# A change to a kernel

A Trainium2 kernel in raw Bass. Each change is traced through the code before it is run; then its result is given, and at the end why.

## The inputs

From the reference program:

~~~python
kernel_name = 'mk_conv_preact_d4_conv_nchw16_r2_52a106'
~~~

The reference program's inputs, by name, type and shape:

~~~text
x: float32 [8, 16, 64, 64]
L0_conv_W: float32 [4, 4, 48, 48, 3, 3]
L0_conv_b: float32 [4, 4, 48]
L1_conv_weight: float32 [16, 16, 3, 3]
L2_conv_base_weight: float32 [16, 16, 9, 9]
L2_conv_spline_weight: float32 [16, 16, 9, 9, 8]
L2_conv_spline_scaler: float32 [16, 16, 9, 9]
L2_conv_bias_weight: float32 [16]
L3_conv_combinator: float32 [16, 144]
L3_conv_bias: float32 [16]
~~~

## The kernel

This version passes the check below. Parts that the changes do not touch are left out, as marked.

~~~python
from contextlib import ExitStack
import numpy as np
import concourse.bass as bass
from concourse import mybir
P = 128
C = 16
WD = 64
HT = 64
PIX = 512
B = 8
K3 = 3
NG = 3
KC = K3 * C
TAPS = 9
TRIPLE = 3
HALO = 2 * C
YI = 8
YB = 8
BASES = 8
# ... lines 20 to 25 left out
PAIRS = 5
RQ = 16
RX = 32
RW = RX + 1
TS = RQ * RW
EVEN = (RQ + 1) * RW
PATCH = EVEN + TS
HOFF = EVEN
SEG = 1 + EVEN + TS
# ... lines 35 to 42 stand in the diff
SLOTS_1 = 3
SSLOT = 2 * SEG + 1
TOP = 1 + EVEN
RIGHT, UP, DOWN = range(3)
GN_EPS = 1e-5
class Cell:
    def __init__(self, k, n_in, outs):
        self.k, self.n_in, self.outs = k, n_in, outs
        self.m = len(outs)
        self.kind = f"{n_in}{self.m}"
        self.pieces = 2 if self.kind == "33" else 1
# ... lines 54 to 60 stand in the diff
        for row in range(4):
            k = col * 4 + row
            n_in = 1 if col == 0 else 2 if row in (0, 3) else 3
            outs = []
            if col < 3:
                outs.append((RIGHT, k + 4, 0))
            elif row == 3:
                outs.append((RIGHT, None, 0))
            if row > 0 and col < 3:
                outs.append((UP, k + 3, 1))
            if row < 3:
                outs.append((DOWN, k + 1, 0 if col == 0 else 1 if row == 2 else 2))
            cells.append(Cell(k, n_in, outs))
    return cells
ROW_AT = (0, EVEN, RW)
def shifted(seg, s, dx):
    x = s + dx - 1
    return seg[x % 2] + 1 + (x - x % 2) // 2
def terms(kind, h, s):
    todo = []
    if kind == "33":
        own, rest = (-1, LEAD), (2 * LEAD - 1, 3 * LEAD)
        for dx in range(K3):
            at = shifted(own, s, dx)
            todo += [(0, at, P, dx * 96), (1, at, P, dx * 96), (0, at, P, 288 + dx * 96)]
    if kind == "13":
        rest = (h * HOFF - 1, SEG + h * HOFF)
    if kind in ("33", "13"):
        first = 576 if kind == "33" else 0
# ... lines 90 to 96 stand in the diff
            for dx in range(2):
                at, tile = ROW_AT[h + dy] + dx, ((1 - dx) * 2 + 1 - dy) if n == 2 else ((2 - dy) * 2 + 1 - dx)
                todo += [(0, at, P, tile * P), (1, at, P, tile * P), (0, at, P, (2 * n + tile) * P)]
    if kind == "12":
        for dy in range(2):
            for dx in range(2):
                todo.append((1, ROW_AT[h + dy] + dx, P, ((1 - dx) * 2 + 1 - dy) * P))
            todo.append((0, ROW_AT[h + dy] + 1, P, (4 + 1 - dy) * P))
    if kind == "31":
        for dy in range(3):
            for dx in range(2):
                todo.append((1, PATCH + ROW_AT[dy] + dx, P, (12 + (2 - dy) * 2 + 1 - dx) * P))
            todo.append((0, PATCH + ROW_AT[dy] + 1, P, (18 + 2 - dy) * P))
    return todo
COPIES = {"33": [(1, 2 * LEAD, 2 * LEAD, 2 * LEAD), (0, 2 * LEAD, 3 * LEAD, LEAD - 1),
                 (0, 3 * LEAD + 1, 2 * LEAD, LEAD - 1)],
          "13": [(1, 0, 0, 2 * SEG), (0, 0, SEG, SEG - 1), (0, SEG + 1, 0, SEG - 1)],
          "12": [(1, 0, 0, PATCH), (0, 1, 0, PATCH - 1)],
          "31": [(1, PATCH, PATCH, PATCH), (0, PATCH + 1, PATCH, PATCH - 1)],
          "22": [], "21": []}
COLUMNS = {"33": 4 * LEAD, "13": 2 * SEG, "12": PATCH, "22": PATCH, "21": PATCH, "31": 2 * PATCH}
OWN_COLUMNS = {"33": 2 * LEAD, "31": PATCH}
W_AT = {5: 0, 9: 0, 6: 1056, 10: 1056, 1: 2112, 2: 2592, 13: 3072,
        4: 5760, 8: 5760, 7: 6784, 11: 6784, 0: 7808, 3: 7808, 14: 5760, 12: 8576, 15: 8576}
WA_SIZE = 8576 + 12 * P
W2_SIZE = 2 * (FEATS + PAIRS) * 2 * P
CLEARS = [(0, 1536), (1536, 3072), (3072, 4416), (4416, 5760), (5760, W2_SIZE)]
L3_AT = W2_SIZE
def build(nc, x, l0w, l0b, l1w, l2base, l2spline, l2scale, l2bias, l3w, l3bias, consts, out):
    F32, F32R = mybir.dt.float32, mybir.dt.float32r
    ALU, ACT = mybir.AluOpType, mybir.ActivationFunctionType
# ... lines 128 to 140 stand in the diff
        columns = 288 if cell.m == 3 else 512
        if cell.kind == "31":
            TP[cell.k] = [nc.dram_tensor(f"taps{cell.k}{g}", (2, 2, n, C, 2, columns), F32, kind="Internal").ap()
                          for g, n in (("a", 2), ("b", 1))]
        else:
            shape = (2, 4, cell.n_in, C, columns) if cell.m == 3 else (2, 2, cell.n_in, C, 2, columns)
            TP[cell.k] = [nc.dram_tensor(f"taps{cell.k}", shape, F32, kind="Internal").ap()]
    TPK = nc.dram_tensor("taps_kan", (2, 2, KC, FEATS * 4 * C), F32, kind="Internal").ap()
    pieces_before, chunks_before, stores_before = [0], [0], [4]
    for cell in cells:
        stores_before.append(stores_before[-1] + cell.stores)
        for b in range(B):
# ... lines 153 to 158 stand in the diff
        s = piece_step(i)
        return chunks_before[s] + cells[s // B].chunks * (i - pieces_before[s] + 1) // cells[s // B].pieces
    TURN_STEPS = {(k, 2): f"cell{k + 2}" for k in range(NC - 2)}
    TURN_STEPS.update({(5, 5): "circular", (9, 5): "conv", (10, 5): "kan"})
    TURNS = ["cell0", "cell1"] + [TURN_STEPS[step] for step in sorted(TURN_STEPS)]
    TURN_AT = {name: n + 1 for n, name in enumerate(TURNS)}
    tp_after, total = {}, 0
    for name in TURNS:
        if name == "kan":
            total += 16 * 4
        elif name.startswith("cell"):
# ... lines 170 to 176 left out
    EVENT_AT = {event: n + 2 for n, event in enumerate(EVENTS)}
    ctx = ExitStack()
    with ctx:
        def sb(name, shape, dt=F32):
            return ctx.enter_context(nc.sbuf_tensor(name, shape, dt))
# ... lines 182 to 188 stand in the diff
        W3 = sb("W3", [P, 2, 4, P], F32R)
        KS = sb("KS", [P, 1782])
        RAW = [sb(f"RAW{i}", [NG * C, NG * C * 9]) for i in range(2)]
        RAW_ONE = [sb(f"RAW_ONE{i}", [C, C * 9]) for i in range(2)]
        KAN = sb("KAN", [P, FEATS * K3, KC])
        OT = sb("OT", [4 * C, 2, RQ, WD])
        G = sb("G", [P, P])
        CB = sb("CB", [P, CB_COLUMNS])
        IDF = sb("IDF", [NG * C, NG * C])
        BN_IN = sb("BN_IN", [NG * C, C])
        BN_REP = sb("BN_REP", [NG * C, YI, C])
        BIAS = sb("BIAS", [P, NC])
        OB_IN = sb("OB_IN", [2, C])
        OB_REP = sb("OB_REP", [2, YI, C])
        OB = sb("OB", [P, 2])
        STATS = sb("STATS", [P, B, 6])
        MV = sb("MV", [P, B, 2])
        GM = sb("GM", [P, B, 2])
        NV = sb("NV", [P, B])
        VE = sb("VE", [P, B])
# ... lines 209 to 211 left out
        TWOS = sb("TWOS", [P, 1])
        NHALF = sb("NHALF", [P, B])
        RS = sb("RS", [P, B])
        NBI = sb("NBI", [P, B])
        EDGE = sb("EDGE", [P, 4, BASES])
        EDGE_HI = sb("EDGE_HI", [P, BASES], F32R)
# ... lines 218 to 225 stand in the diff
        F1 = F[:, :].rearrange("p (s a f) -> p s a f", s=SLOTS_F, a=2)[:, :, :, PATCH + 3:PATCH + 3 + 2 * TS]
        KAN_FLAT = KAN[:, :, :].rearrange("p q k -> p (q k)")
        NS1 = [KAN_FLAT[:, r * TS:(r + 1) * TS] for r in range(2)]
        NS = [KS[:, r * TS:(r + 1) * TS] for r in range(2)]
        SILU = KS[:, 2 * TS:3 * TS]
        NS3 = KAN_FLAT[:, 0:TS]
        FQ = F[:, 0:24 * TS].rearrange("p (s a f) -> p s a f", s=12, a=2)
        FS = WX[:, 0:4 * TS].rearrange("p (s a f) -> p s a f", s=2, a=2)
        UA = [flat[:, (4 + 4 * i) * TS:(8 + 4 * i) * TS] for i in range(2)]
        WW = flat[:, 12 * TS:16 * TS]
        U2 = [flat[:, (16 + 4 * i) * TS:(20 + 4 * i) * TS] for i in range(2)]
        W2SQ = flat[:, 24 * TS:28 * TS]
        L3S = [WA[:, L3_AT:L3_AT + 4 * TS].rearrange("p (q a f) -> p q a f", q=2, a=2)]
        L3S += [F[:, 4 * i * TS:4 * (i + 1) * TS].rearrange("p (q a f) -> p q a f", q=2, a=2) for i in range(2)]
        W2 = WA[:, 0:W2_SIZE]
# ... lines 241 to 246 left out
        def halo_tile(t):
            return feature(FEATS + t)
# ... lines 249 to 266 left out
        pool_const = sem("pool_const")
        bias_rep = sem("bias_rep")
        bias_done = sem("bias_done")
        bias_ready = sem("bias_ready")
        st_clear = sem("st_clear")
# ... lines 272 to 277 stand in the diff
        image_stored = [sem(f"image_stored{b}") for b in range(B)]
        image_loaded = [sem(f"image_loaded{q}") for q in range(SLOTS_K)]
# ... lines 280 to 286 left out
        norm_ready = sem("norm_ready")
        xn_ready = sem("xn_ready")
# ... lines 289 to 294 stand in the diff
        turned = sem("turned")
        turned_hi = sem("turned_hi")
# ... lines 297 to 310 left out
        halo_rows = [sem(f"halo_rows{r}") for r in range(KAN_SETS + 1)]
        out_staged = sem("out_staged")
# ... lines 313 to 390 stand in the diff
            if name in ("circular", "conv"):
                return C, 720, 1, K3, 144, KC, KC
            cell = cells[int(name[4:])]
            if cell.m == 3:
                return cell.n_in * C, 720, 0, 9, 80, C, KC
            if cell.m == 2:
                return cell.n_in * C, 800, 1, K3, 160, HALO, 3 * HALO
            return cell.n_in * C, 720, 1, K3, 144, KC, KC
        def taps_view(name, part):
            rows, size, skip, n, step, first, run = taps_shape(name)
            every = WT[0:rows, part, 0:size].rearrange("p (n f) -> p n f", f=step)
            return every[:, skip:skip + n, first:first + run]
        def turned_view(name):
            rows, _, _, n, _, _, run = taps_shape(name)
            return TR_BANK[0:rows, 0:n * run].rearrange("p (n f) -> p n f", f=run)
        def tap_stores(name):
# ... lines 407 to 413 left out
            for part in range(2):
                for v in range(4):
                    first = 0
                    for tp in TP[cell.k]:
# ... lines 418 to 423 left out
                        elif cell.m == 2:
                            r, s = divmod(v, 2)
                            src = WT[rows, part, 0:800].bitcast(F32).rearrange("p (y f) -> p y f", y=5)
                            yield (tp[part, r, :, :, s].rearrange("g c (t f) -> (g c) t f", t=4),
                                   src[:, r:r + 4, s * HALO:(s + 4) * HALO])
                        else:
                            r, s = divmod(v, 2)
                            src = WT[rows, part, 0:720].bitcast(F32).rearrange("p (x f) -> p x f", x=5)
                            yield (tp[part, r, :, :, s].rearrange("g c (t f) -> (g c) t f", t=4),
                                   src[:, s:s + 4, r * C:(r + 8) * C])
        def cell_spread(cell):
            def to(rows, at, n, t=None):
                dst = WA[rows, W_AT[cell.k] + at:W_AT[cell.k] + at + n].bitcast(F32)
                return dst if t is None else dst.rearrange("p (t f) -> p t f", t=t)
            low, high, every = slice(0, 4 * C), slice(4 * C, P), slice(0, P)
            taps = TP[cell.k][0]
# ... lines 440 to 446 stand in the diff
                yield to(low, at + 288, 192), taps[1, :, g, :, 96:288]
                yield to(high, at + 288, 96), taps[1, :, g, :, 0:96]
            elif cell.kind == "22":
                for part in range(2):
                    src = taps[part].rearrange("r g c s (t f) -> (r g c s) t f", t=4)
                    for dx in range(2):
                        yield to(every, (part * 2 + dx) * 2 * P, 2 * P, 4), src[:, :, dx * 2 * HALO:(dx + 1) * 2 * HALO]
            elif cell.kind == "12":
                hi, lo = (taps[part].rearrange("r g c s (t f) -> (r g c s) t f", t=4) for part in range(2))
                for dx in range(2):
                    for rows in (low, high):
                        yield to(rows, dx * 2 * P, 2 * P, 4), hi[:, :, dx * 2 * HALO:(dx + 1) * 2 * HALO]
                for dx, rows in enumerate((low, high)):
                    yield to(rows, 4 * P, 2 * P, 4), lo[:, :, dx * 2 * HALO:(dx + 1) * 2 * HALO]
# ... lines 461 to 485 left out
        def halo_weights(part, t, dx):
            return 4 * FEATS * P + ((part * PAIRS + t) * 2 + dx) * P
        def order_at(t):
            return t // 2 + (0 if t % 2 == 0 else PAIRS)
        def kan_spread(what):
            def blocks(first, n):
                return W2[:, first:first + n * 4 * 4 * C].bitcast(F32).rearrange("p (u f) -> p u f", f=4 * C)
            for part in range(2):
                for s in range(2):
                    src = TPK[part, s].rearrange("p (u f) -> p u f", f=C)
                    if what == part:
                        for y in range(4):
                            first, last = max(y - 1, 0), min(y + 1, 3)
                            rows = slice(s * 4 * C + first * C, s * 4 * C + (last + 1) * C)
                            ky = first - y + 1
                            yield (blocks(own_tile(part, 0, 0), FEATS)[rows, :, y * C:(y + 1) * C],
                                   src[ky * C:(ky + last - first + 1) * C])
                    if what == 2:
                        for odd in range(2):
                            n = PAIRS - odd
                            for side in range(2):
                                row, y = odd * 4 * C + side * HALO + s * C, 3 * side
                                yield (blocks(halo_weights(part, 0, 0), n)[row:row + C, :, y * C:(y + 1) * C],
                                       src[2 * side * C:(2 * side + 1) * C, odd * 4 * PAIRS:(odd * PAIRS + n) * 4])
# ... lines 510 to 517 stand in the diff
            for cell in cells[par::2]:
                n += dma_total(cell_spread(cell))
# ... lines 520 to 522 left out
        def used(b, what):
            return b * PER + ("group0", "silu", "group1", "halo").index(what) + 1
        def image_halos(own, halo, wrap):
            for side, y in enumerate((3, 0)):
                for s in range(2):
                    src = own[s * 4 * C + y * C:s * 4 * C + (y + 1) * C].bitcast(F32)
                    dst = halo[side * HALO + s * C:side * HALO + (s + 1) * C].bitcast(F32)
                    if side == 0:
                        yield dst[:, :, RW:TS], src[:, :, 0:TS - RW]
# ... lines 532 to 545 left out
        def _(sp):
            xv = x.rearrange("b c (q r) w -> b r c q w", r=4)
            for b in range(B):
                for y in range(2):
                    rows = b % 2 * 4 * C + y * C
                    sp.dma_start(XROW[rows:rows + C, b // 2], xv[b, y]).then_inc(x_loaded[b // 2], 16)
            def load_taps(k):
                sp.dma_start(RAW[k % 2][:, :], l0w[k // 4, k % 4].rearrange("o i k d -> o (i k d)"))\
                  .then_inc(raw_loaded[k % 2], 16)
            sp.dma_start(RAW_ONE[0][:, :], l1w.rearrange("o i k d -> o (i k d)")).then_inc(single_loaded, 16)
            sp.dma_start(RAW_ONE[1][:, :], l3w).then_inc(single_loaded, 16)
            sp.wait_ge(turned, TURN_AT["cell0"])
            load_taps(2)
            def l1_halos(j):
                z = j % SLOTS_1
                sp.wait_ge(l1_lo, j + 1)
                for dst, src in image_halos(F1[:, z, :, 0:TS], F1[:, z, :, TS:2 * TS], True):
# ... lines 563 to 571 stand in the diff
                for dst, src in input_loads(s):
                    sp.dma_start(dst, src).then_inc(image_loaded[q], 16)
                if b == 4 and k + 3 < NC:
                    sp.wait_ge(turned, TURN_AT[f"cell{k + 1}"])
# ... lines 576 to 580 left out
            def feature_halo(t, done):
                own, halo = feature(t), halo_tile(t // 2)
                first = t % 2 * 4 * C
                for dst, src in image_halos(own, halo[first:first + 4 * C], False):
                    sp.dma_start(dst, src).then_inc(done, 16)
            def l3_halos(b):
                slot = l3_slot(b)
                sp.wait_ge(l3_lo, b + 1)
                for dst, src in image_halos(slot[:, 0], slot[:, 1], False):
                    sp.dma_start(dst, src).then_inc(l3_halo[max(0, b - B + 3)], 16)
            sp.wait_ge(edge_done, 1)
            sp.wait_ge(l3_clear, 1)
            for b in range(B):
                if b:
                    sp.wait_ge(tile_used, used(b - 1, "halo"))
                for g in range(KAN_SETS):
                    sp.wait_ge(feat_lo, KAN_SETS * b + g + 1)
                    for t in range(GROUP * g, GROUP * (g + 1)):
                        feature_halo(t, halo_rows[g])
                    if g == 0:
                        sp.wait_ge(silu_lo, b + 1)
# ... lines 602 to 605 left out
            sp.wait_ge(l3_clear, 2)
            l3_halos(B - 2)
            l3_halos(B - 1)
            for b in range(B - 3, B):
                sp.wait_ge(out_staged, b + 1)
                for dst, src in list(out_dmas(b))[0:2]:
                    sp.dma_start(dst, src).then_inc(stored[b % 2], 16)
            for b in range(B - 2, B):
                sp.wait_ge(stored[b % 2], sync_stores(b))
        @block.gpsimd
        def _(pool):
            xv = x.rearrange("b c (q r) w -> b r c q w", r=4)
            for b in range(B):
                for y in range(2, 4):
                    rows = b % 2 * 4 * C + y * C
                    pool.dma_start(XROW[rows:rows + C, b // 2], xv[b, y]).then_inc(x_loaded_pool[b // 2], 16)
            pool.memset(TWOS[:, :], 2.0)
            pool.memset(NHALF[:, :], -0.5).then_inc(pool_const, 1)
            pool.wait_ge(pool_const, 1)
            def norm(par, images, n):
                pool.wait_ge(nv_ready, n)
                pool.tensor_tensor(RS[:, images], VE[:, par], NHALF[:, par], ALU.pow).then_inc(pool_norm, 1)
# ... lines 628 to 632 left out
            def clear_taps(name):
                n = TURN_AT[name]
                before = TURNS[n - 2]
                if before in ("circular", "conv"):
                    loaded, to = (w1_loaded, W1) if before == "circular" else (w3_loaded, W3)
                    pool.wait_ge(loaded, dma_total(single_spread(to)))
                pool.wait_ge(tp_stored, tp_after[before])
# ... lines 640 to 645 left out
            def spread_cell(k, b, parts):
                if b == 0:
                    pool.wait_ge(tp_stored, tp_after[f"cell{k}"])
                dmas = list(cell_spread(cells[k]))
                for dst, src in dmas[share(len(dmas), b, parts):share(len(dmas), b + 1, parts)]:
                    pool.dma_start(dst, src).then_inc(w_loaded[k % 2], 16)
            def spread_single(name, b):
                to, loaded = (W1, w1_loaded) if name == "circular" else (W3, w3_loaded)
# ... lines 654 to 656 left out
                dmas = list(single_spread(to))
                for dst, src in dmas[share(len(dmas), b, 3):share(len(dmas), b + 1, 3)]:
                    pool.dma_start(dst, src).then_inc(loaded, 16)
# ... lines 660 to 706 left out
            def clear_w2(n):
                first, last = CLEARS[n]
                pool.memset(W2[:, first:last].bitcast(F32), 0.0).then_inc(w2_clear, 1)
            def spread_kan(what, b, parts):
# ... lines 711 to 713 left out
                dmas = list(kan_spread(what))
                for dst, src in dmas[share(len(dmas), b, parts):share(len(dmas), b + 1, parts)]:
# ... lines 716 to 718 left out
            spread_cell(0, 0, 1)
            store_taps("cell1")
# ... lines 721 to 727 stand in the diff
                if b == 0 and k:
                    pool.wait_ge(out_done, chunks_before[s])
# ... lines 730 to 744 left out
                if k == 5 and b == 6:
                    kan_mask(range(4))
# ... lines 747 to 753 stand in the diff
                    if at <= s < at + 3:
                        spread_single(name, s - at)
# ... lines 756 to 780 left out
            for r in range(2):
                last = pool.memset(KS[:, r * TS:(r + 1) * TS], 0.0)
# ... lines 783 to 789 stand in the diff
            pool.wait_ge(edge_ready, 1)
            pool.wait_ge(l1_done, B)
            pool.wait_ge(tp_stored, tp_after[TURNS[-1]])
            pool.wait_ge(w3_loaded, dma_total(single_spread(W3)))
            pool.wait_ge(norm_ready, EVENT_AT[1, B - 2])
            n = 0
            for t in range(PAIRS - 1):
                tile = halo_tile(t).rearrange("p a (y w) -> p a y w", w=RW)
                for side in range(2):
                    for odd in range(2):
                        rows = slice(odd * 4 * C, (odd + 1) * 4 * C)
                        for part, value in enumerate((EDGE_HI[:, :].bitcast(F32), EDGE[:, 3, :])):
                            const = value[rows, 2 * t + odd:2 * t + odd + 1].broadcast_to([4 * C, RW])
                            pool.tensor_copy(tile[rows, part, side * (RQ - 1)], const).then_inc(edge_step, 1)
# ... lines 804 to 810 stand in the diff
                pool.wait_ge(out_staged, b + 1)
                for dst, src in dmas:
# ... lines 813 to 816 left out
                    out_part(b - 1, out_dmas(b - 1))
            norm_event(2, B - 2)
# ... lines 819 to 825 stand in the diff
            for b in range(B - 3, B):
                out_part(b, list(out_dmas(b))[2:4])
# ... lines 828 to 830 left out
        def _(act):
# ... lines 832 to 849 left out
                    last = normalise(wide(dst)[rows, :, s:s + RX], pixels(X[rows, b]), b, rows)
                return last
# ... lines 852 to 858 stand in the diff
            def evacuate(s, chunks):
                k, b = divmod(s, B)
                cell = cells[k]
                to = staged(s)[0:cell.rows]
                for c in chunks:
                    n = chunks_before[s] + c
                    at = 1 + (c // 2 * HOFF + c % 2 * (SEG + 1) if cell.m == 3 else c * HOFF)
                    act.wait_ge(out_done, n + 1)
                    act.activation(wide(to[:, at:at + TS])[:, :, 0:RX], pixels(RING_BANK[n % SLOTS_O][0:cell.rows, :]),
                                   ACT.Relu, bias=BIAS[0:cell.rows, k:k + 1]).then_inc(evac_done, 1)
            def l1_rows(j):
# ... lines 870 to 874 left out
                for s in range(2):
                    rows = slice(s * 4 * C, (s + 1) * 4 * C)
                    to, source = (RX, 0) if s == 0 else (0, RX - 1)
# ... lines 878 to 882 left out
                act.activation(F1[:, z, 0, 0:TS], ns, ACT.Copy).then_inc(l1_hi, 1)
# ... lines 884 to 893 left out
            for b in range(B):
# ... lines 895 to 897 left out
                normalise(wide(XS[:, b % 3, 1:1 + TS])[:, :, 0:RX], pixels(X[:, b]), b).then_inc(xn_ready, 1)
            act.wait_ge(bias_ready, 1)
            split_hi(0, 0)
            for s in range(STEPS):
# ... lines 902 to 908 left out
                elif s >= SLOTS_S:
                    act.wait_ge(added[0], (s - SLOTS_S) % B + 1)
                half = (cell.chunks + 1) // 2
# ... lines 912 to 961 left out
            act.wait_ge(lo_ready, TOTP)
# ... lines 963 to 993 left out
            for b in range(B - 3, B):
                if b == B - 2:
                    act.wait_ge(l3_clear, 2)
                l3_rows(b)
        @block.vector
        def _(dve):
# ... lines 1000 to 1006 stand in the diff
                nc.vector.tensor_tensor(taps_view(name, 1), turned_view(name), taps_view(name, 0).bitcast(F32),
                                        ALU.subtract).then_inc(turned_lo, 1)
# ... lines 1009 to 1098 left out
            def split_lo(s):
                cell = cells[s // B]
                for h in range(cell.pieces):
                    slot = (pieces_before[s] + h) % SLOTS_F
                    dve.wait_ge(hi_ready, pieces_before[s] + h + 1)
                    own = OWN_COLUMNS.get(cell.kind)
                    lo, raw, hi = piece_view(s, h, 1), raw_view(s, h), piece_view(s, h, 0).bitcast(F32)
                    if own is None:
                        last = nc.vector.tensor_tensor(lo, raw, hi, ALU.subtract)
                    elif cell.kind == "33":
                        nc.vector.tensor_tensor(lo[:, 0:2], raw[:, 0:2], hi[:, 0:2], ALU.subtract)
                        last = nc.vector.tensor_tensor(lo[0:4 * C, 2:4], raw[0:4 * C, 2:4], hi[0:4 * C, 2:4],
                                                       ALU.subtract)
                    else:
# ... lines 1113 to 1118 stand in the diff
                    last.then_inc(lo_ready, 1)
            def l1_split_lo(j):
                dve.wait_ge(l1_hi, j + 1)
                z = j % SLOTS_1
                nc.vector.tensor_tensor(F1[:, z, 1, 0:TS], NS1[j % 2], F1[:, z, 0, 0:TS].bitcast(F32), ALU.subtract)\
# ... lines 1124 to 1130 left out
            for s in range(STEPS):
# ... lines 1132 to 1136 left out
                if k == NC - 1:
                    dve.wait_ge(evac_done, chunks_before[s + 1])
                    nc.vector.tensor_tensor(pixels(X[:, b]), pixels(X[:, b]),
                                            wide(staged(s)[:, 1:1 + TS])[:, :, 0:RX], ALU.add).then_inc(added[0], 1)
# ... lines 1141 to 1157 left out
            def update(b):
                dve.wait_ge(tile_used, used(b, "halo"))
                nc.vector.scalar_tensor_tensor(X[:, b], OUT_BANK[b % 2][:, :], OB[:, 0:1], X[:, b], ALU.add, ALU.add)\
                    .then_inc(added[2], 1)
                dve.wait_ge(added[2], b + 1)
                image_stats(2, b)
# ... lines 1164 to 1167 left out
            def last_update(b):
# ... lines 1169 to 1173 left out
                for s in range(2):
                    rows = slice(s * 4 * C, (s + 1) * 4 * C)
                    last = nc.vector.scalar_tensor_tensor(
# ... lines 1177 to 1221 left out
            update(B - 2)
# ... lines 1223 to 1226 left out
            update(B - 1)
            tail(2, B - 1)
            last_update(B - 3)
            l3_split_lo(B - 1)
            last_update(B - 2)
            last_update(B - 1)
# ... lines 1233 to 1238 stand in the diff
                pe.wait_ge(nv_ready, max(1, n - 2))
                pe.wait_ge(turned_lo, len(TURNS))
# ... lines 1241 to 1243 left out
            def turn(name):
# ... lines 1245 to 1248 left out
                if name == "kan":
                    pe.wait_ge(kan_ready, 2)
                    for t in range(FEATS):
                        for dx in range(K3):
                            last = nc.tensor.matmul(view[:, order_at(t), (2 - dx) * C:(3 - dx) * C],
                                                    KAN[:, t * K3 + dx, :], REP, start=True, stop=True)
                elif name in ("circular", "conv"):
                    pe.wait_ge(single_loaded, 32)
                    raw = RAW_ONE[0][:, :].rearrange("o (c t) -> o t c", t=TAPS) if name == "circular" \
# ... lines 1258 to 1263 left out
                else:
# ... lines 1265 to 1267 left out
                    raw = RAW[k % 2][:, :].rearrange("o (i t) -> o t i", t=TAPS)
                    groups = [g for g, _, _ in cell.outs]
                    step = groups[1] - groups[0] if cell.m > 1 else 1
                    pick = IDF[:, :].rearrange("o (g c) -> o g c", c=C)[:, groups[0]:groups[-1] + 1:step]
                    for q in range(TAPS):
                        ky, kx = divmod(q, K3)
                        if cell.m == 3:
                            to = view.rearrange("p (x o) f -> p x o f", o=3)[:, kx, :, (2 - ky) * C:(3 - ky) * C]
                        elif cell.m == 2:
                            to = view[:, 2 - ky, (2 - kx) * HALO:(3 - kx) * HALO]
                        else:
                            to = view[:, 2 - kx, (2 - ky) * C:(3 - ky) * C]
                        last = nc.tensor.matmul(to, raw[:, q, 0:cell.n_in * C], pick, start=True, stop=True)
                last.then_inc(turned, 1)
            PRODUCTS = ((0, 0), (0, 1), (1, 0))
            def products(bank, todo, open_, close):
                todo = [(weights[wp], moving[fp]) for weights, moving in todo for wp, fp in PRODUCTS]
# ... lines 1285 to 1288 left out
            def at_shift(tile, rows, dx):
                return [wide(tile[0:rows, part])[:, :, dx:dx + RX] for part in range(2)]
            def cell_step(s):
# ... lines 1292 to 1296 left out
                for p in range(cell.pieces):
                    i = pieces_before[s] + p
                    pe.wait_ge(hi_ready, i + 1)
                    pe.wait_ge(lo_ready, i + 1)
                    for c in range(per_piece):
# ... lines 1302 to 1306 left out
                        todo = terms(cell.kind, h, parity)
                        for j, (part, at, rows, tile) in enumerate(todo):
                            first = W_AT[k] + tile
                            last = nc.tensor.matmul(bank, WA[0:rows, first:first + cell.rows],
                                                    wide(FP[0:rows, i % SLOTS_F, part, at:at + TS])[:, :, 0:RX],
                                                    start=j == 0, stop=j == len(todo) - 1)
                        last.then_inc(out_done, 1)
# ... lines 1314 to 1320 stand in the diff
                z = j % SLOTS_1
                pe.wait_ge(l1_lo, j + 1)
# ... lines 1323 to 1325 left out
                single_step(OUT_BANK[j % 2], W1, F1[:, z, :, 0:TS], F1[:, z, :, TS:2 * TS]).then_inc(l1_done, 1)
# ... lines 1327 to 1336 left out
            for s in range(STEPS):
# ... lines 1338 to 1341 left out
                if k == NC - 1:
                    if b == 0:
                        pe.wait_ge(w1_loaded, dma_total(single_spread(W1)))
# ... lines 1345 to 1357 left out
            pe.wait_ge(w3_loaded, dma_total(single_spread(W3)))
            pe.wait_ge(edge_done, 1)
# ... lines 1360 to 1368 stand in the diff
                pe.wait_ge(l3_lo, b + 1)
                pe.wait_ge(l3_halo[z], 4 * 16 * (b + 1 if z == 0 else 1))
                if b >= 2:
                    pe.wait_ge(out_staged, b - 1)
                single_step(LAST_BANK[b % 2], W3, l3_slot(b)[:, 0], l3_slot(b)[:, 1]).then_inc(l3_done, 1)
            for b in range(B):
# ... lines 1375 to 1377 left out
                for g in range(KAN_SETS):
                    pe.wait_ge(feat_hi, KAN_SETS * b + g + 1)
                    pe.wait_ge(feat_lo, KAN_SETS * b + g + 1)
                    todo = [(own_weights(t, dx), at_shift(feature(t), P, dx))
                            for t in range(GROUP * g, GROUP * (g + 1)) for dx in range(2)]
                    products(bank, todo, g == 0, False).then_inc(tile_used, 1)
                    if g == 0:
# ... lines 1385 to 1388 left out
                        todo = [(own_weights(BASES, dx), at_shift(feature(BASES), P, dx)) for dx in range(2)]
                        products(bank, todo, False, False).then_inc(tile_used, 1)
# ... lines 1391 to 1399 left out
                halo_step(bank, PAIRS - 1, True).then_inc(tile_used, 1)
# ... lines 1401 to 1412 left out
    at = P + NG * C
# ... lines 1414 to 1430 left out
    rows = np.arange(3 * HALO)
# ... lines 1432 to 1436 left out
def kernel(**inputs):
# ... lines 1438 to 1441 left out
    for name in _INS:
        a = np.ascontiguousarray(inputs[name])
        arrays[f"in_{name}"] = a
        args.append(nc.dram_tensor(f"in_{name}", a.shape, mybir.dt.from_np(a.dtype), kind="ExternalInput").ap())
    consts = shape_constants()
    arrays["in_consts"] = consts
    args.append(nc.dram_tensor("in_consts", consts.shape, mybir.dt.float32, kind="ExternalInput").ap())
# ... lines 1449 to 1452 left out
~~~

## The check

Each version is built for the chip and then run in the instruction-level simulator with its race detector on. The run must end, and the outputs must be finite and agree with the reference within bounds. A version can fail by a data race, a semaphore race, a deadlock, NaN or inf, wrong values, a read of memory that it has not written, or a refusal by the build. The simulator fills memory that was never written with NaN and refuses most reads of bytes that still belong to an earlier tile. The race detector takes semaphore waits and drains, with what follows from them, as order. Queue order serves between TensorE's matmuls and transposes, except in the row-tile case below; on another engine it does not order a compute instruction's write after an earlier compute instruction's read, whatever the distance. It also counts as data races, when nothing orders them, two engines on one PSUM bank and 32-partition quadrant, reads included; two matmuls from different row tiles of one tiling mode into one bank and quadrant; and two Pool instructions in which different Q7 cores both read or both write the same 16 partitions, the cores being counted from each operand's start partition. A wait on an engine's compute instruction covers its earlier compute instructions. Most reads of SBUF or PSUM bytes last written under another tensor's name are refused, padding included.

## Change 1, to the kernel above

~~~diff
--- before.py
+++ after.py
@@ -35,8 +35,7 @@
 LEAD = 1 + TS
 HALF = B // 2
 PIECE = 2 * SEG
-KSLOT = 4 * SEG
-SLOTS_K = 2
+SLOTS_K = 4
 SLOTS_F = 3
 SLOTS_S = 3
 SLOTS_O = 4
@@ -54,7 +53,8 @@
         self.chunks = {3: 4, 2: 2, 1: 1}[self.m]
         self.rows = 6 * C if self.m == 3 else P
         self.in_rows = 4 * C if n_in == 1 else P
-        self.stores = 0 if outs[0][1] is None else 3 if self.m == 3 else 4
+        self.stores = 0 if outs[0][1] is None else 1 if self.m == 3 else 4
+        self.halves = 2 if self.kind == "33" else 1
 def lattice():
     cells = []
     for col in range(4):
@@ -90,7 +90,7 @@
         for dx in range(K3):
             todo.append((1, shifted(rest, s, dx), P, first + dx * 96))
         todo.append((0, shifted(rest, s, 1), P, first + 288))
-        todo.append((0, shifted(rest, s, 2), 4 * C, first + 384))
+        todo.append((0, shifted(rest, s, 2), P, first + 384))
     if kind in ("22", "21", "31"):
         n = 2 if kind == "22" else 3
         for dy in range(n):
@@ -128,13 +128,13 @@
     cells = lattice()
     NC = len(cells)
     STEPS = NC * B
-    tile_row, n_rows = {}, 0
-    for cell in reversed(cells):
-        for t, n in enumerate((min(cell.n_in, 2), cell.n_in - 2)):
-            if n > 0:
-                tile_row[cell.k, t] = n_rows
-                n_rows += B * 2 * n * C
-    LAT = nc.dram_tensor("lattice", (n_rows + 2 * B * HALO, 2 * SEG), F32, kind="Internal").ap()
+    first_row, source_of, n_rows = {None: 0}, {(0, 0): (None, 0)}, B * HALO
+    for cell in cells:
+        first_row[cell.k] = n_rows
+        n_rows += B * cell.m * HALO
+        for o, (_, target, g) in enumerate(cell.outs):
+            source_of[target, g] = (cell.k, o)
+    LAT = nc.dram_tensor("lattice", (n_rows, 2 * SEG), F32, kind="Internal").ap()
     LATS = LAT.rearrange("x (s f) -> (x s) f", s=2)
     TP = {}
     for cell in cells:
@@ -153,6 +153,14 @@
             pieces_before.append(pieces_before[-1] + cell.pieces)
             chunks_before.append(chunks_before[-1] + cell.chunks)
     TOTP, TOTCH = pieces_before[-1], chunks_before[-1]
+    halves_before, copied_before, last_user, user = [0], [0], [], {}
+    for s in range(STEPS):
+        cell = cells[s // B]
+        halves = [(halves_before[s] + i) % SLOTS_K for i in range(cell.halves)]
+        last_user.append(max((user[q] for q in halves if q in user), default=None))
+        user.update((q, s) for q in halves)
+        halves_before.append(halves_before[s] + cell.halves)
+        copied_before.append(copied_before[s] + (cell.pieces if COPIES[cell.kind] else 0))
     def piece_step(i):
         return max(s for s in range(STEPS) if pieces_before[s] <= i)
     def chunks_to(i):
@@ -182,7 +190,7 @@
         def sem(name):
             return ctx.enter_context(nc.semaphore(name))
         X = sb("X", [P, B, PIX])
-        S = sb("S", [P, SLOTS_K * KSLOT + SLOTS_S * SSLOT])
+        S = sb("S", [P, SLOTS_K * PIECE + SLOTS_S * SSLOT])
         F = sb("F", [P, SLOTS_F * 2 * PIECE], F32R)
         WA = sb("WA", [P, WA_SIZE], F32R)
         WX = sb("WX", [P, 8 * P + 1600], F32R)
@@ -218,8 +226,7 @@
         W1 = WX[:, 0:8 * P].rearrange("p (a t m) -> p a t m", a=2, m=P)
         WT = WX[0:KC, 8 * P:8 * P + 1600].rearrange("p (a f) -> p a f", a=2)
         flat = S[:, :]
-        KR = flat[:, 0:SLOTS_K * KSLOT].rearrange("p (q f) -> p q f", q=SLOTS_K)
-        ST = flat[:, SLOTS_K * KSLOT:SLOTS_K * KSLOT + SLOTS_S * SSLOT].rearrange("p (z f) -> p z f", z=SLOTS_S)
+        ST = flat[:, SLOTS_K * PIECE:SLOTS_K * PIECE + SLOTS_S * SSLOT].rearrange("p (z f) -> p z f", z=SLOTS_S)
         XROW = flat[:, 0:HALF * RQ * WD].rearrange("p (i y w) -> p i y w", i=HALF, w=WD)
         XS = KS[:, 0:3 * TOP].rearrange("p (z f) -> p z f", z=3)
         FP = F[:, :].rearrange("p (s a f) -> p s a f", s=SLOTS_F, a=2)
@@ -272,6 +279,7 @@
         kr_clear = sem("kr_clear")
         wt_clear = sem("wt_clear")
         w2_clear = sem("w2_clear")
+        wa_clear = sem("wa_clear")
         ns_clear = sem("ns_clear")
         ns3_clear = sem("ns3_clear")
         l3_clear = sem("l3_clear")
@@ -289,6 +297,7 @@
         dve_step = sem("dve_step")
         hi_ready = sem("hi_ready")
         lo_ready = sem("lo_ready")
+        raw_read = sem("raw_read")
         out_done = sem("out_done")
         evac_done = sem("evac_done")
         added = [sem(f"added{blk}") for blk in range(3)]
@@ -313,78 +322,86 @@
         stored = [sem("stored0"), sem("stored1")]
         stored_pool = [sem("stored_pool0"), sem("stored_pool1")]
         block = ctx.enter_context(nc.Block())
+        def dma_total(dmas):
+            return 16 * len(list(dmas))
+        def raw_slot(s):
+            first = halves_before[s] % SLOTS_K * PIECE
+            return flat[:, first:first + cells[s // B].halves * PIECE]
         def raw_view(s, h):
-            cell, q = cells[s // B], s % SLOTS_K
+            cell, raw = cells[s // B], raw_slot(s)
             if cell.kind == "33":
-                return KR[:, q].rearrange("p (t f) -> p t f", t=4)[:, :, h * HOFF:h * HOFF + LEAD]
-            return KR[0:cell.in_rows, q, 0:COLUMNS[cell.kind]]
+                return raw.rearrange("p (t f) -> p t f", t=4)[:, :, h * HOFF:h * HOFF + LEAD]
+            return raw[0:cell.in_rows, 0:COLUMNS[cell.kind]]
         def piece_view(s, h, part):
             cell, slot = cells[s // B], (pieces_before[s] + h) % SLOTS_F
             to = FP[0:cell.in_rows, slot, part, 0:COLUMNS[cell.kind]]
             return to.rearrange("p (t f) -> p t f", t=4) if cell.kind == "33" else to
         def staged(s):
             return ST[:, s % SLOTS_S]
-        def tile_rows(k, t, b, r=0):
-            n = min(cells[k].n_in, 2) if t == 0 else 1
-            return tile_row[k, t] + (b * 2 + r) * n * C, n * C
-        def target_row(k, g, b, r):
-            first, n = tile_rows(k, g // 2, b, r)
-            return first + g % 2 * C
-        def every(first, step, n):
-            return LAT[first:first + n * step].rearrange("(a d) f -> a d f", a=n)
+        def target_row(p, b, o, r):
+            m = 1 if p is None else cells[p].m
+            return first_row[p] + b * m * HALO + (r * m + o if m < 3 else 2 * o + r) * C
+        def source_row(k, g, b, r):
+            p, o = source_of[k, g]
+            return target_row(p, b, o, r)
+        def row_loads(rows, k, g, b):
+            even, odd = (source_row(k, g, b, r) for r in range(2))
+            if odd == even + C:
+                yield rows[C:3 * C], LAT[even:even + HALO]
+            else:
+                yield rows[C:2 * C], LAT[even:even + C]
+                yield rows[2 * C:3 * C], LAT[odd:odd + C]
+            top, bottom = (rows[row * C:(row + 1) * C].rearrange("c (s f) -> c s f", s=2) for row in (0, 3))
+            even, odd = (LAT[first:first + C].rearrange("c (s f) -> c s f", s=2) for first in (even, odd))
+            yield top[:, :, 0:LEAD], odd[:, :, TS:TS + LEAD]
+            yield top[:, :, HOFF:HOFF + LEAD], odd[:, :, 0:LEAD]
+            yield bottom[:, :, 0:LEAD], even[:, :, HOFF:HOFF + LEAD]
+            yield bottom[:, :, HOFF:HOFF + LEAD], even[:, :, RW:RW + LEAD]
+        def patch_loads(even_rows, odd_rows, k, g, b):
+            even, odd = (LATS[2 * first:2 * first + HALO] for first in (source_row(k, g, b, r) for r in range(2)))
+            yield even_rows, even[:, 0:PATCH]
+            yield odd_rows[:, 0:EVEN], odd[:, TS:PATCH]
+            yield odd_rows[:, EVEN:PATCH], odd[:, 0:TS]
         def input_loads(s):
             k, b = divmod(s, B)
-            cell, q = cells[k], s % SLOTS_K
-            for t in range(1 if cell.n_in < 3 else 2):
-                first, n = tile_rows(k, t, b)
+            cell, raw = cells[k], raw_slot(s)
+            for g in range(cell.n_in):
+                t, n = g // 2, min(cell.n_in, 2) if g < 2 else 1
                 if cell.m == 3:
-                    col = t * 2 * SEG
-                    yield KR[n:3 * n, q, col:col + 2 * SEG], LAT[first:first + 2 * n]
-                    top, bottom = (KR[row * n:(row + 1) * n, q, col:col + 2 * SEG].rearrange("c (s f) -> c s f", s=2)
-                                   for row in (0, 3))
-                    even, odd = (LAT[first + r * n:first + (r + 1) * n].rearrange("c (s f) -> c s f", s=2)
+                    yield from row_loads(raw[g % 2 * 4 * C:(g % 2 + 1) * 4 * C, t * PIECE:(t + 1) * PIECE], k, g, b)
+                else:
+                    even, odd = (raw[(r * n + g % 2) * HALO:(r * n + g % 2 + 1) * HALO, t * PATCH:(t + 1) * PATCH]
                                  for r in range(2))
-                    yield top[:, :, 0:LEAD], odd[:, :, TS:TS + LEAD]
-                    yield top[:, :, HOFF:HOFF + LEAD], odd[:, :, 0:LEAD]
-                    yield bottom[:, :, 0:LEAD], even[:, :, HOFF:HOFF + LEAD]
-                    yield bottom[:, :, HOFF:HOFF + LEAD], even[:, :, RW:RW + LEAD]
-                else:
-                    col, n = t * PATCH, 2 * n
-                    even, odd = (LATS[2 * first + r * n:2 * first + (r + 1) * n] for r in range(2))
-                    yield KR[0:n, q, col:col + PATCH], even[:, 0:PATCH]
-                    yield KR[n:2 * n, q, col:col + EVEN], odd[:, TS:PATCH]
-                    yield KR[n:2 * n, q, col + EVEN:col + PATCH], odd[:, 0:TS]
+                    yield from patch_loads(even, odd, k, g, b)
         def output_stores(s):
             k, b = divmod(s, B)
             cell, st = cells[k], staged(s)
-            to = [(target, g) for _, target, g in cell.outs if target is not None]
             if cell.m == 3:
-                for o, (target, g) in enumerate(to):
-                    first, second = (target_row(target, g, b, r) for r in range(2))
-                    dst = LAT[first:first + HALO] if second == first + C else every(first, second - first, 2)[:, 0:C]
-                    yield dst, st[o * HALO:(o + 1) * HALO, 1:1 + 2 * SEG]
+                first = target_row(k, b, 0, 0)
+                yield LAT[first:first + 3 * HALO], st[0:3 * HALO, 1:1 + 2 * SEG]
             elif cell.m == 2:
                 for r in range(2):
-                    first, second = (target_row(target, g, b, r) for target, g in to)
+                    first = target_row(k, b, 0, r)
                     for s2 in range(2):
                         rows = (2 * r + s2) * HALO
-                        yield (every(first, second - first, 2)[:, 0:C, s2 * SEG:(s2 + 1) * SEG],
+                        yield (LAT[first:first + HALO, s2 * SEG:(s2 + 1) * SEG],
                                st[rows:rows + HALO, 1 - s2:1 - s2 + SEG])
             else:
-                yield from image_store(to[0][0], to[0][1], b, st)
-        def image_store(k, g, b, st):
-            first, second = (target_row(k, g, b, r) for r in range(2))
-            dst = LAT[first:first + HALO] if second == first + C else every(first, second - first, 2)[:, 0:C]
+                yield from image_store(k, b, st)
+        def image_store(p, b, st):
+            first = target_row(p, b, 0, 0)
+            dst = LAT[first:first + HALO]
             for s in range(2):
                 for h in range(2):
                     rows = s * 4 * C + h * HALO
                     if h == 0:
-                        yield dst[..., s * SEG:s * SEG + EVEN + s], st[rows:rows + HALO, 1 - s:TOP]
+                        yield dst[:, s * SEG:s * SEG + EVEN + s], st[rows:rows + HALO, 1 - s:TOP]
                     else:
-                        yield dst[..., s * SEG + EVEN + s:(s + 1) * SEG], st[rows:rows + HALO, 1:2 + TS - s]
-        loads_before = [[0], [0]]
+                        yield dst[:, s * SEG + EVEN + s:(s + 1) * SEG], st[rows:rows + HALO, 1:2 + TS - s]
+        loads_after, loaded = [], [0] * SLOTS_K
         for s in range(STEPS):
-            loads_before[s % SLOTS_K].append(loads_before[s % SLOTS_K][-1] + len(list(input_loads(s))))
+            loaded[halves_before[s] % SLOTS_K] += dma_total(input_loads(s))
+            loads_after.append(loaded[halves_before[s] % SLOTS_K])
         def taps_shape(name):
             if name == "kan":
                 return KC, 720, 0, FEATS, 80, C, KC
@@ -440,7 +457,8 @@
             if cell.m == 3:
                 if cell.n_in == 3:
                     for part in range(2):
-                        yield to(every, part * 288, 288), taps[part, :, 0:2].rearrange("z g c f -> z (g c) f")
+                        for g, rows in enumerate((low, high)):
+                            yield to(rows, part * 288, 288), taps[part, :, g]
                 at, g = (576, 2) if cell.n_in == 3 else (0, 0)
                 for rows in (low, high):
                     yield to(rows, at, 288), taps[0, :, g]
@@ -510,8 +528,6 @@
         def share(n, b, parts):
             b = min(max(b, 0), parts)
             return n * b // parts
-        def dma_total(dmas):
-            return 16 * len(list(dmas))
         w_after = {}
         for par in range(2):
             n = 0
@@ -563,9 +579,11 @@
                     sp.dma_start(dst, src).then_inc(l1_halo[z], 16)
             for s in range(STEPS):
                 k, b = divmod(s, B)
-                q = s % SLOTS_K
-                if s >= SLOTS_K:
-                    sp.wait_ge(lo_ready, pieces_before[s - SLOTS_K + 1])
+                q, before = halves_before[s] % SLOTS_K, last_user[s]
+                if before is not None and COPIES[cells[before // B].kind]:
+                    sp.wait_ge(raw_read, copied_before[before + 1])
+                elif before is not None:
+                    sp.wait_ge(lo_ready, pieces_before[before + 1])
                 if s == 4 * B:
                     sp.wait_ge(kr_clear, 4)
                 sp.wait_ge(image_stored[b], 16 * stores_before[k])
@@ -721,7 +739,7 @@
             norm(slice(0, B), slice(0, B), 1)
             for b in range(B):
                 pool.wait_ge(xn_ready, b + 1)
-                for dst, src in image_store(0, 0, b, XS[:, b % 3]):
+                for dst, src in image_store(None, b, XS[:, b % 3]):
                     pool.dma_start(dst, src).then_inc(image_stored[b], 16)
             for s in range(STEPS):
                 k, b = divmod(s, B)
@@ -747,7 +765,8 @@
                 if k == 5 and b == 7:
                     kan_mask(range(4, 8))
                 if k in (1, 2) and b in (1, 3):
-                    pool.memset(KR[4 * C:P, k - 1, (b // 2) * 2 * SEG:(b // 2 + 1) * 2 * SEG], 0.0).then_inc(kr_clear, 1)
+                    half = 2 * (k - 1) + b // 2
+                    pool.memset(flat[4 * C:P, half * PIECE:(half + 1) * PIECE], 0.0).then_inc(kr_clear, 1)
                 if k + 1 < NC:
                     spread_cell(k + 1, b, 7)
                 for name, at in (("circular", 5 * B + 6), ("conv", 9 * B + 6)):
@@ -783,7 +802,7 @@
             last.then_inc(ns_clear, 1)
             norm_event(1, 3)
             pool.wait_ge(out_done, TOTCH)
-            pool.memset(L3S[0][0:4 * C, 1].bitcast(F32), 0.0).then_inc(l3_clear, 1)
+            pool.memset(L3S[0][:, 1].bitcast(F32), 0.0).then_inc(l3_clear, 1)
             norm_event(1, 4)
             norm_event(1, 5)
             norm_event(1, 6)
@@ -804,7 +823,7 @@
                             n += 1
                             pool.wait_ge(edge_step, n)
             for part in range(2):
-                pool.memset(halo_tile(PAIRS - 1)[0:4 * C, part].bitcast(F32), 0.0)
+                pool.memset(halo_tile(PAIRS - 1)[:, part].bitcast(F32), 0.0)
             pool.memset(NS3, 0.0).then_inc(edge_done, 1)
             norm_event(1, 7)
             def out_part(b, dmas):
@@ -819,7 +838,7 @@
             pool.wait_ge(tile_used, used(B - 1, "group0"))
             pool.wait_ge(halo_rows[0], B * 64 * GROUP)
             for i in range(2):
-                last = pool.memset(L3S[1 + i][0:4 * C, 1].bitcast(F32), 0.0)
+                last = pool.memset(L3S[1 + i][:, 1].bitcast(F32), 0.0)
             last.then_inc(l3_clear, 1)
             out_part(B - 4, out_dmas(B - 4))
             norm_event(2, B - 1)
@@ -852,7 +871,7 @@
             def split_hi(s, h):
                 i = pieces_before[s] + h
                 if h == 0:
-                    act.wait_ge(image_loaded[s % SLOTS_K], 16 * loads_before[s % SLOTS_K][s // SLOTS_K + 1])
+                    act.wait_ge(image_loaded[halves_before[s] % SLOTS_K], loads_after[s])
                 if i >= SLOTS_F:
                     act.wait_ge(out_done, chunks_to(i - SLOTS_F))
                 act.activation(piece_view(s, h, 0), raw_view(s, h), ACT.Copy).then_inc(hi_ready, 1)
@@ -1000,7 +1019,12 @@
             steps = iter(range(1, 10000))
             nc.vector.memset(WT[:, :, :].bitcast(F32), 0.0).then_inc(wt_clear, 1)
             nc.vector.memset(XS[:, :, :], 0.0)
-            nc.vector.memset(KR[:, 1].rearrange("p (t f) -> p t f", t=4)[:, :, LEAD:HOFF], 0.0)
+            gaps = flat[:, 2 * PIECE:4 * PIECE].rearrange("p (t f) -> p t f", t=4)
+            nc.vector.memset(gaps[:, :, LEAD:HOFF], 0.0)
+            for first in (960, 2016, 2496, 2976):
+                nc.vector.memset(WA[4 * C:P, first:first + 96].bitcast(F32), 0.0)
+            nc.vector.memset(W1[4 * C:P, :, 2:4].bitcast(F32), 0.0)
+            nc.vector.memset(W3[4 * C:P, :, 2:4].bitcast(F32), 0.0).then_inc(wa_clear, 1)
             nc.vector.memset(ST[:, :, :], 0.0).then_inc(st_clear, 1)
             def turned_lo_part(name):
                 dve.wait_ge(turned_hi, TURN_AT[name])
@@ -1113,6 +1137,8 @@
                         nc.vector.tensor_tensor(lo[:, 0:own], raw[:, 0:own], hi[:, 0:own], ALU.subtract)
                         last = nc.vector.tensor_tensor(lo[0:4 * C, own:], raw[0:4 * C, own:], hi[0:4 * C, own:],
                                                        ALU.subtract)
+                    if COPIES[cell.kind]:
+                        last.then_inc(raw_read, 1)
                     for part, to, source, n in COPIES[cell.kind]:
                         last = nc.vector.tensor_copy(FP[4 * C:P, slot, part, to:to + n],
                                                      FP[0:4 * C, slot, 0, source:source + n])
@@ -1233,6 +1259,7 @@
         @block.tensor
         def _(pe):
             pe.wait_ge(const_loaded, 6 * 16)
+            pe.wait_ge(wa_clear, 1)
             def group_means(blk, b):
                 n = EVENT_AT[blk, b]
                 par = n % B
@@ -1314,7 +1341,7 @@
             def single_step(bank, weights, own, halo):
                 todo = [((weights[:, 0, 1 - dx], weights[:, 1, 1 - dx]), at_shift(own, P, dx)) for dx in range(2)]
                 products(bank, todo, True, False)
-                todo = [((weights[0:4 * C, 0, 3 - dx], weights[0:4 * C, 1, 3 - dx]), at_shift(halo, 4 * C, dx))
+                todo = [((weights[:, 0, 3 - dx], weights[:, 1, 3 - dx]), at_shift(halo, P, dx))
                         for dx in range(2)]
                 return products(bank, todo, False, True)
             def l1_step(j):
@@ -1360,9 +1387,8 @@
             def own_weights(t, dx):
                 return [W2[:, own_tile(part, order_at(t), 1 - dx):][:, 0:P] for part in range(2)]
             def halo_step(bank, t, close):
-                rows = P if t < PAIRS - 1 else 4 * C
-                todo = [([W2[0:rows, halo_weights(part, t, 1 - dx):][:, 0:P] for part in range(2)],
-                         at_shift(halo_tile(t), rows, dx)) for dx in range(2)]
+                todo = [([W2[:, halo_weights(part, t, 1 - dx):][:, 0:P] for part in range(2)],
+                         at_shift(halo_tile(t), P, dx)) for dx in range(2)]
                 return products(bank, todo, False, close)
             def l3_step(b):
                 z = max(0, b - B + 3)
~~~

### Trace

1. The hunks, in order.
- Constants: `KSLOT` goes; `SLOTS_K = 4` halves of `PIECE`.
- Cell: `stores` becomes 1 for m == 3; new `halves`.
- `terms`: the dx=2 rest term reads P rows.
- `LAT` rows are keyed by producer; new tables `halves_before`, `copied_before`, `last_user`.
- `S`, `ST` and `raw_slot` replace `KR`; new semaphores `wa_clear`, `raw_read`.
- Loads, stores and `loads_after` are rewritten; the "33" weight spread goes per group.
- SP waits on `raw_read` or `lo_ready`; ACT waits on `loads_after`.
- Pool memsets widen to P rows; DVE memsets gaps, WA, W1 and W3 upper rows.
- DVE increments `raw_read`; PE waits `wa_clear`; `single_step` and `halo_step` read P rows.

2. Sizes. TS=528, EVEN=561, SEG=1090, PIECE=2180, LEAD=529, PATCH=1089. The four halves end at 8720, as 2*KSLOT did, so `ST` does not move. The widest half is "13", 2*SEG=2180, which just fits in 2180; "31" takes 2*PATCH=2178. Space is unchanged.

3. Can a "33" start at half 3 and run into `ST`? Every cell has 8 steps, so `halves_before` at a cell start is a multiple of 8: cell 5 starts at 40. Its steps use halves (0,1), (2,3), (0,1). Always even, so no overrun.

4. Reuse of halves. s=0 to 3 have `last_user` None; s=4 waits `raw_read` >= 1 (cell 0 is "12"). s=40 (cell 5) takes halves 0 and 1, users 36 and 37, so `lo_ready` >= pieces_before[38]. Cell 7 after cell 6 ("33") waits `raw_read`, two counts per step. `last.then_inc(raw_read, 1)` sits on the final subtract. Do the later copies still read raw? They read `FP[0:4 * C, slot, 0, ...]`, not raw. ACT's read is earlier through `hi_ready`. A wait on DVE covers its earlier instructions, so mixed users are covered too.

5. Load counts. "33" uses q 0 or 2 only, and `loads_after[s]` accumulates per q. A later DMA on the same q is issued only after the former step's reader is done, so two in-flight steps cannot fill one another's count, the hazard the Trainium skill's DMA page warns of. `image_stored[b]` is awaited at 16*stores_before[k], all earlier stores of the image. One yield for m=3 matches `stores` 1; m=2 and m=1 yield 4, and the input image 4.

6. Early contents. Half 1 (2180..4360) now lies in XROW (0..4096). Is it loaded while XROW is read? The load waits `image_stored`, which follows `norm(slice(0, B), ...)` over all images, hence X is filled. Halves 2 and 3 have their gaps zeroed by DVE before those statistics, so the cell 0 loads at s=2 are later. "13" reads 0:2*SEG; the gap at 3799..3831 of half 1 is inside XROW, written on all 128 rows. `kr_clear` touches the same bytes as before.

7. LAT rows. m=3: `(2 * o + r) * C` matches staging rows o*HALO + r*C, 96 rows in one store. m=2: r*2C + o*C against staging (2r+s2)*HALO with o inside. m=1: r*C. Per image m*HALO rows, allocated B*m*HALO; the input has rows 0..255. `source_of` for cell 5: g0 from cell 1 (RIGHT), g1 from cell 2 (UP, o=1), g2 from cell 4 (DOWN). All are earlier cells. Cell 15's target None merely sets a key nobody asks for.

8. Layouts. "33" rows are now g*64 + row*C, and the spread writes `taps[part, :, g]`, (4, C, 288), into 64 low or high rows: the same order. For "22", raw rows (r*2+g)*32 agree with `(r g c s)`. For "31", t=1 has n=1, rows r*32 at PATCH.

9. The dx=2 term on P rows. Upper weights must be zero. "33": 576+384=960 and 1056+960=2016; "13": 2112+384=2496 and 2592+384=2976. The DVE loop clears exactly these, 96 wide. The spread writes high rows only to at+288..at+384, so 864..960 for cell 5; the zeros stay. Cells 9 and 10 reuse 0 and 1056; cell 13 begins at 3072.

10. Are the upper data finite? "33" s=0 reads part 0 from 3*LEAD+1 to 3*LEAD+527; the copy fills 3*LEAD+1..3*LEAD+528. s=1 reads 2*LEAD+1..2*LEAD+527; the copy fills 2*LEAD..2*LEAD+527. "13" s=0, h=1 ends at SEG+1088, copy to 2*SEG-1; s=1, h=1 ends at 1088, copy to 1088. All written, and PE waits `lo_ready`.

11. Cell 4 ("22") now leaves data in upper rows of halves 1 and 3, columns 0..1088, where "33" keeps t=1. ACT copies it into upper part 0; the copies overwrite all but 3*LEAD-1 and 3*LEAD. Column 3*LEAD is read only in part 1, which the full copy fills; 3*LEAD-1 is never reached. For "31" the uncovered column is PATCH, while part 0 terms start at PATCH+1. The stale values do not matter.

12. `single_step` on P rows, l1: F1 halo columns are 1620..2147 of each part. Upper rows there were written by the "13" copies (part 1 to 2179, part 0 from 1091 to 2179) in all three slots, and later by cells 13 and 14. The name is F throughout, and PE has waited for those pieces. Cell 15 writes only 0..1088. W1 and W3 upper tiles 2:4 are DVE zeros behind `wa_clear`. Left-out `single_spread` lines do not let its rows be checked.

13. L3 and KAN halos: `L3S[0][:, 1]` is cleared after all `out_done`. `L3S[1]` and `L3S[2]` are cleared after group0 use and `halo_rows[0]`, whose DMAs read upper rows too. SP issues l3 halos after `l3_clear`, and PE waits `l3_halo`. `halo_tile(PAIRS - 1)` is cleared on P rows before `edge_done`, after `l1_done` B. Its W2 upper weights are zero: `clear_w2` covers all rows and the odd spread has n=PAIRS-1.

14. Deadlock? DVE's opening memsets wait on nothing, so `wa_clear` arrives. SP at s=32 waits `kr_clear` 4, made by Pool at step 19, which needs no load of s>=32. Memsets start at partition 64 on 4-byte views, legal.

15. Forecast. No fault follows from the printed lines. The riskiest new access is PE's P-row read with upper weights at 960; `WA[4 * C:P, first:first + 96]` with `pe.wait_ge(wa_clear, 1)` closes it. What remains open is in omitted lines.

Verdict before the run: it passes the check (chance of passing: 84 in 100).

### Result

The version passed the check. It also gave the right result on a Trainium2 chip.

## Why change 1 passed

A near version failed with a data race:

~~~text
RaceCondition: Serialization hazard (Pool instruction with Q7 core 4 writing SBUF partitions 64-79 then Pool instruction with Q7 core 0 writing SBUF partitions 64-79): the earlier instruction is Pool instruction #21 and engine Pool is only synchronized with Pool instructions through #4 when the current instruction issues; two Q7 cores both reading, or both writing, the same 16 SBUF partitions at the same time can corrupt data and hang the Pool engine (seen on trn2 hardware). Make the Pool engine wait for the earlier instruction's completion before it issues the current one.
Earlier instruction:
I-1894 :  PL Memset out=[dt.float32@TWOS_set:[[1, 128], [1, 1]]] mode=Const constant=1073741824 
[cut]
~~~

From that version to this one:

~~~diff
--- before.py
+++ after.py
@@ -639,6 +639,4 @@
                     pool.dma_start(XROW[rows:rows + C, b // 2], xv[b, y]).then_inc(x_loaded_pool[b // 2], 16)
             pool.memset(TWOS[:, :], 2.0)
-            pool.memset(W1[4 * C:P, :, 2:4].bitcast(F32), 0.0)
-            pool.memset(W3[4 * C:P, :, 2:4].bitcast(F32), 0.0)
             pool.memset(NHALF[:, :], -0.5).then_inc(pool_const, 1)
             pool.wait_ge(pool_const, 1)
@@ -1025,6 +1023,7 @@
             nc.vector.memset(gaps[:, :, LEAD:HOFF], 0.0)
             for first in (960, 2016, 2496, 2976):
-                last = nc.vector.memset(WA[4 * C:P, first:first + 96].bitcast(F32), 0.0)
-            last.then_inc(wa_clear, 1)
+                nc.vector.memset(WA[4 * C:P, first:first + 96].bitcast(F32), 0.0)
+            nc.vector.memset(W1[4 * C:P, :, 2:4].bitcast(F32), 0.0)
+            nc.vector.memset(W3[4 * C:P, :, 2:4].bitcast(F32), 0.0).then_inc(wa_clear, 1)
             nc.vector.memset(ST[:, :, :], 0.0).then_inc(st_clear, 1)
             def turned_lo_part(name):
@@ -1262,5 +1261,4 @@
             pe.wait_ge(const_loaded, 6 * 16)
             pe.wait_ge(wa_clear, 1)
-            pe.wait_ge(pool_const, 1)
             def group_means(blk, b):
                 n = EVENT_AT[blk, b]
~~~

The place where it could most easily have broken is the zeroing of the upper rows of `W1` and `W3`, which `single_step` now reads. The near version did it on Pool, between `pool.memset(TWOS[:, :], 2.0)` and the memset of `NHALF`. `TWOS` starts at partition 0, so core 4 writes partitions 64-79. `W1[4 * C:P, :, 2:4]` starts at 64, so core 0 writes the same 64-79, with no wait between them. The message names the `TWOS` memset, cores 4 and 0, and synchronization only through #4. The later instruction is cut from the text; the `W1` memset is likely.

The deciding rule comes from the check and the message: Q7 cores are counted from the operand's start partition. The Trainium skill's GPSIMD page agrees that consecutive Pool instructions are no barrier between cores.

In this version `TWOS` and `NHALF` are neighbours, both starting at 0, so each core keeps its own partitions. The zeroing is on the Vector engine, ending in `nc.vector.memset(W3[4 * C:P, :, 2:4].bitcast(F32), 0.0).then_inc(wa_clear, 1)`. `pe.wait_ge(wa_clear, 1)` covers that memset and the earlier `WA` and `W1` ones. The remaining Pool memset from partition 64, `flat[4 * C:P, ...]`, has left-out neighbours; the pass shows no race there in the simulator.

The trace in hindsight. The forecast was right. Steps 9, 12 and 14 decided it: zeroed weights, finite upper data and `wa_clear` before every matmul. One sentence of step 9 is false as written: high rows are written not only at at+288..at+384, since `for rows in (low, high): yield to(rows, at, 288)` and the per-group spread write them below that too. Its conclusion stands, because none of these writes reaches 960..1056. The recounted offsets 960, 2016, 2496, 2976, halo columns 1620..2147 and step 19 all hold.

A gap remains. Step 14 closes the memsets with "start at partition 64 on 4-byte views, legal" and never counts Q7 cores for the shifted Pool memset or its neighbours, which is the hazard the near version met. Step 12 says openly that `single_spread` is left out; the pass settles that its rows give right values. Step 14's deadlock question is settled as well.

To carry over. When a change adds or moves a Pool memset whose operand starts at a partition other than its neighbours' start, count the Q7 cores from each start partition and look for a completion wait between instructions that put different cores on the same 16 partitions.
